# A change to a kernel

A Trainium2 kernel in raw Bass. Each change is traced through the code before it is run; then its result is given, and at the end why.

## The inputs

From the reference program:

~~~python
kernel_name = 'mk_gps_d1_gnn_r8_305a37'
~~~

The reference program's inputs, by name, type and shape:

~~~text
x: float32 [12500, 256]
src: int32 [200000]
dst: int32 [200000]
L0_gnn_weight: float32 [256, 256]
L0_gnn_attn_l: float32 [4, 64]
L0_gnn_attn_r: float32 [4, 64]
L0_mix_Wq: float32 [256, 256]
L0_mix_Wk: float32 [256, 256]
L0_mix_Wv: float32 [256, 256]
L0_mix_Wm: float32 [256, 256]
L0_mix_W1: float32 [512, 512]
L0_mix_W2: float32 [512, 256]
L0_mix_g1: float32 [256]
L0_mix_b1: float32 [256]
L0_mix_g2: float32 [256]
L0_mix_b2: float32 [256]
L0_ffn_sW1: float32 [256, 256]
L0_ffn_sb1: float32 [256]
L0_ffn_sW2: float32 [256, 128]
L0_ffn_sb2: float32 [128]
L0_ffn_sW3: float32 [128, 256]
L0_ffn_sb3: float32 [256]
L0_ffn_eW1: float32 [4, 256, 128]
L0_ffn_eb1: float32 [4, 128]
L0_ffn_eW2: float32 [4, 128, 64]
L0_ffn_eb2: float32 [4, 64]
L0_ffn_eW3: float32 [4, 64, 256]
L0_ffn_eb3: float32 [4, 256]
L0_ffn_gW: float32 [256, 4]
L0_ffn_gb: float32 [4]
~~~

## The kernel

This version passes the check below. Parts that the changes do not touch are left out, as marked.

~~~python
from contextlib import ExitStack
import concourse.bass as bass
from concourse import mybir
F32 = mybir.dt.float32
F32R = mybir.dt.float32r
I32 = mybir.dt.int32
ALU = mybir.AluOpType
ACT = mybir.ActivationFunctionType
AXX = mybir.AxisListType.X
N_NODES = 12500
C = 256
HEADS, HEAD_CH = 4, 64
MIX_HEADS, MIX_CH = 8, 32
EXPERTS, TOPK = 4, 2
LN_EPS, ATT_EPS = 1e-5, 1e-6
P = 128
R = 125
T = 4
GR = R * T
NG = N_NODES // GR
CK = C // P
BANK = 512
XT_W = C + HEADS
XA_W = XT_W + HEADS
KX_W = C + 2
KD_STEP = P + 16
W_AT, W_TOTAL = {}, 0
for _name, _chunks, _cols in (("Wq", 2, 256), ("W1", 4, 512), ("W2", 4, 256), ("sW1", 2, 256), ("sW2", 2, 128),
                              ("sW3", 1, 256), ("eW1", 8, 128), ("eW2", 4, 128), ("eW3", 2, 256)):
    W_AT[_name] = (W_TOTAL, _cols)
    W_TOTAL += _chunks * _cols
SEMAPHORES = (
# ... lines 33 to 44 stand in the diff
    ctx = ExitStack()
    with ctx:
        def sb(name, shape, dt=F32, stack=ctx):
            return stack.enter_context(nc.sbuf_tensor(name, shape, dt))
        S = {name: ctx.enter_context(nc.semaphore("s_" + name)) for name in SEMAPHORES}
        def due(count):
            return not isinstance(count, int) or count > 0
        table_xt = nc.dram_tensor("table_xt", [N_NODES, XT_W], F32)
# ... lines 53 to 58 stand in the diff
            return t[:].rearrange("p j n -> p (j n)")
        src_rows = A["src"][0:N_NODES].rearrange("(g p j) -> g p j", p=R, j=T)
# ... lines 61 to 70 left out
        b2_bc = sb("b2_bc", [R, C])
# ... lines 72 to 75 left out
        e2_bias = sb("e2_bias", [P, 2])
        beats = sb("beats", [R, EXPERTS, 2, EXPERTS])
# ... lines 78 to 84 stand in the diff
        rs = [sb(f"rs_{n}", [R, T]) for n in "xmyzv"]
        nm = [sb(f"nm_{n}", [R, T]) for n in "xmyzv"]
# ... lines 87 to 92 stand in the diff
        attn_bc = sb("attn_bc", [P, 2, C], stack=ctx0)
# ... lines 94 to 101 stand in the diff
        w_raw = sb("w_raw", [P, W_TOTAL], stack=ctx1)
        wk_hi = sb("wk_hi", [P, CK, C], F32R, stack=ctx1)
# ... lines 104 to 106 left out
        x1T_hi = [sb(f"x1T_hi{n}", [P, CK, GR], F32R, stack=ctx1) for n in range(2)]
        x1T_lo = [sb(f"x1T_lo{n}", [P, CK, GR], F32R, stack=ctx1) for n in range(2)]
# ... lines 109 to 117 left out
        xn1 = [sb(f"xn1_{n}", [R, T, C], stack=ctx1) for n in range(2)]
        xr_hi = [sb(f"xr_hi{n}", [R, T, KX_W], F32R, stack=ctx1) for n in range(2)]
# ... lines 120 to 123 left out
        xts = [sb(f"xts{n}", [R, T, XT_W], stack=ctx1) for n in range(2)]
# ... lines 125 to 130 left out
        base = sb("base", [R, T, C])
        xmid = [sb(f"xmid{n}", [R, T, C]) for n in range(2)]
        scaleT = sb("scaleT", [P, GR], F32R)
        mT_hi = sb("mT_hi", [P, CK, GR], F32R)
        mT_lo = sb("mT_lo", [P, CK, GR], F32R)
        pad = sb("pad", [P, P])
        kden = sb("kden", [P, CK, T * KD_STEP])
        den_sel = sb("den_sel", [P, CK, T, P], F32R)
# ... lines 139 to 141 left out
        z_hi = sb("z_hi", [P, CK, GR], F32R)
        z_lo = sb("z_lo", [P, CK, GR], F32R)
        s1_hi = sb("s1_hi", [P, 2, GR], F32R)
        s1_lo = sb("s1_lo", [P, 2, GR], F32R)
        e1_hi = sb("e1_hi", [P, 4, GR], F32R)
        e1_lo = sb("e1_lo", [P, 4, GR], F32R)
        s2_hi = sb("s2_hi", [P, GR], F32R)
        s2_lo = sb("s2_lo", [P, GR], F32R)
        relu = [sb(f"relu{n}", [P, 2, GR]) for n in range(3)]
        gb_bc = sb("gb_bc", [R, EXPERTS])
        logitsT = sb("logitsT", [P, GR])
# ... lines 153 to 158 left out
        rank = sb("rank", [R, T, EXPERTS])
        top_e = sb("top_e", [R, T, EXPERTS])
# ... lines 161 to 166 stand in the diff
        def rowt(b, j):
            return psum[0:R, b + j // 2, (j % 2) * C:(j % 2 + 1) * C]
# ... lines 169 to 174 left out
        def split_mm(pe, out, w, x, first, last):
            (wh, wl), (xh, xl) = w, x
            pe.matmul(out, wh, xh, start=first, stop=False)
            pe.matmul(out, wh, xl, start=False, stop=False)
# ... lines 179 to 187 left out
        def dma16(v, par):
            return 16 * (v // 2 + 1) if isinstance(v, int) else 8 * (v - par) + 16
        def load_idx(sp, v, par):
            sp.dma_start(idx[par][:, 0, :], src_rows[v]).then_inc(S[f"idx{par}"], 16)
            sp.dma_start(idx[par][:, 1, :], dst_rows[v]).then_inc(S[f"idx{par}"], 16)
# ... lines 193 to 204 left out
        def enter_phase2(eng):
            eng.wait_ge(S["p1_pe"], 1)
            eng.wait_ge(S["p1_act"], 1)
            eng.wait_ge(S["p1_dve"], 1)
            eng.wait_ge(S["p1_pool"], 1)
            eng.wait_ge(S["tables"], 1)
        @block.sync
# ... lines 212 to 217 stand in the diff
            sp.dma_start(attn_bc[:, 0, :], A["L0_gnn_attn_r"].rearrange("h d -> (h d)").partition_broadcast(P)).then_inc(
                S["w_first"], 16)
            sp.dma_start(attn_bc[:, 1, :], A["L0_gnn_attn_l"].rearrange("h d -> (h d)").partition_broadcast(P)).then_inc(
                S["w_first"], 16)
            load_x(1, 1, "x")
            sp.wait_ge(S["xn1"], T)
            load_x(2, 0, "x")
            sp.wait_ge(S["zeroed"], 1)
            def load(to, of):
                sp.dma_start(to, of, allow_slow_non_contiguous=True).then_inc(S["w_later"], 16)
            load(wr("Wq", 2), rows_of("L0_mix_Wq"))
# ... lines 229 to 245 left out
            load(b2_bc[:], A["L0_mix_b2"].partition_broadcast(R))
# ... lines 247 to 251 left out
            def phase1(v, par):
                if not isinstance(v, int) or v + 3 < NG:
                    sp.wait_ge(S["xn1"], T * (v + 2))
                    load_x(v + 3, 1 - par, "x")
                elif v + 2 <= NG:
# ... lines 257 to 274 stand in the diff
                if c:
                    if due(i - 1):
                        sp.wait_ge(S["out"], i - 1)
                    sp.dma_start(out_rows[i - 2], flat(xmid[par])).then_inc(S[f"st{par}"], 16)
# ... lines 279 to 289 stand in the diff
        def _(pe):
            def transposes(src, b, done, norm=None, before=0):
                for j in range(T):
                    if norm is not None:
                        pe.wait_ge(S[norm], before + j + 1)
                    for c in range(CK):
                        last = pe.transpose(psum[:, b + c, j * R:(j + 1) * R], src[:, j, c * P:(c + 1) * P],
                                            ident[0:R, 0:R])
                last.then_inc(S[done], 1)
            def tile(t, c, j):
                return t[:, c, j * R:(j + 1) * R]
            def p1_transpose(v, par):
                if due(v):
                    pe.wait_ge(S["x1T"], v)
                transposes(xn1[par], 0, "x1t", "xn1", T * v)
            def p1_k(v, par):
                pe.wait_ge(S["x1T"], v + 1)
# ... lines 307 to 313 left out
            def p1_table(v, par, pair):
                if due(2 * v + pair):
                    pe.wait_ge(S["xts"], 2 * v + pair)
# ... lines 317 to 321 left out
                last.then_inc(S["xt_mm"], 1)
            def p1_kx(v, par, pair, first=False, last=False):
                if pair == 0:
                    pe.wait_ge(S["k_split"], v + 1)
                    pe.wait_ge(S["x_split"], v + 1)
                for j in (2 * pair, 2 * pair + 1):
                    for q in range(CK):
                        end = split_mm(pe, psum[:, 6 + q, 0:KX_W],
                                       (k_hi[par][:, j, q * P:(q + 1) * P], k_lo[par][:, j, q * P:(q + 1) * P]),
                                       (xr_hi[par][:, j, :], xr_lo[par][:, j, :]),
# ... lines 332 to 334 left out
            def phase1(v, par, kx=True, more=True):
                p1_k(v, par)
                if more:
                    p1_transpose(v + 1, 1 - par)
                for pair in range(2):
                    p1_table(v, par, pair)
                    if kx:
                        p1_kx(v - 1, 1 - par, pair, first=isinstance(v, int) and v == 1)
            def hidden(name, chunk, o, b, x, n=CK):
                for c in range(n):
                    last = split_mm(pe, colT(b), (wslice(w_hi, name, chunk + c, o * P, P),
# ... lines 346 to 357 stand in the diff
                for j in range(T):
                    for q in range(CK):
# ... lines 360 to 364 left out
            pe.wait_ge(S["w_split1"], 1)
# ... lines 366 to 368 left out
            phase1(NG - 1, (NG - 1) % 2, more=False)
# ... lines 370 to 372 left out
                    last = pe.matmul(psum[:, 0, o:o + 1], wslice(w_raw, "W1", 2 + c, o * P, P), b1_col[:, c:c + 1],
                                     start=c == 0, stop=c == CK - 1)
# ... lines 375 to 381 stand in the diff
                for q in range(CK):
                    last = pe.transpose(psum[:, 4 + c, q * P:(q + 1) * P], kx[:, q, c * P:(c + 1) * P], ident[:])
            last.then_inc(S["kxt_mm"], 1)
            pe.wait_ge(S["kxT"], 1)
            for q in range(CK):
                for c in range(CK):
                    last = pe.matmul(psum[:, 1, q * P:(q + 1) * P], wv[:, c, q * P:(q + 1) * P],
# ... lines 389 to 395 stand in the diff
            last.then_inc(S["p1_pe"], 1)
            def w1_part(half, o, b, x):
                for c in range(CK):
                    k = 2 * half + c
                    last = split_mm(pe, colT(b), (wslice(w_hi, "W1", k, o * P, P), wslice(w_lo, "W1", k, o * P, P)),
                                    (x[0][:, c, :], x[1][:, c, :]), k == 0, k == 3)
                return last
            def w2_pair(i, pair, c):
# ... lines 404 to 406 left out
                if c:
                    if pair == 1:
                        pe.wait_ge(S["e1_relu"], 4 * (i - 2) + 1)
                    elif due(2 * (i - 1)):
                        pe.wait_ge(S["s1_relu"], 2 * (i - 1))
                for j in (2 * pair, 2 * pair + 1):
                    for k in range(4):
                        last = split_mm(pe, rowt(0, j), (tile(h_hi, k, j), tile(h_lo, k, j)),
# ... lines 415 to 421 stand in the diff
                    for j in range(T):
                        last = pe.transpose(psum[:, 5, j * R:(j + 1) * R], scale_rows[:, j, :], ident[0:R, 0:R])
                    last.then_inc(S["scale_t"], 1)
                def logits_of_z():
                    for c in range(CK):
                        pe.matmul(colT(1), gate_w[:, c, 0, :], z_hi[:, c, :], start=c == 0, stop=False)
                        last = pe.matmul(colT(1), gate_w[:, c, 1, :], z_lo[:, c, :], start=False, stop=c == CK - 1)
                    return last
                def hidden_of_xn():
                    w1_part(0, 0, 4, xT)
                    w1_part(0, 1, 5, xT)
                if b:
# ... lines 434 to 441 stand in the diff
                        w1_part(1, o, 4 + o, mT).then_inc(S["h_mm"], 1)
                if c:
                    if not b:
                        if due(i - 1):
                            pe.wait_ge(S["y"], i - 1)
                    transposes(row_z, 0, "zt", "z_norm", T * (i - 2))
# ... lines 448 to 457 stand in the diff
                    if b:
                        if due(4 * (i - 1) + 2):
# ... lines 460 to 463 left out
                    hidden("sW1", 0, 0, 5, zT).then_inc(S["s1_mm"], 1)
                    logits_of_z().then_inc(S["lg_mm"], 1)
                    hidden("sW1", 0, 1, 0, zT).then_inc(S["s1_mm"], 1)
                if a and not started:
# ... lines 468 to 478 stand in the diff
                            pe.wait_ge(S["s1_relu"], 2 * (i - 2) + 1)
                            for j in range(T):
# ... lines 481 to 483 left out
                        hidden("eW1", 2 * e, 0, 1 + e, zT).then_inc(S["e1_mm"], 1)
# ... lines 485 to 498 left out
                if c:
# ... lines 500 to 503 left out
                    hidden("sW2", 0, 0, 4, (s1_hi, s1_lo)).then_inc(S["s2_mm"], 1)
# ... lines 505 to 521 left out
                if a:
# ... lines 523 to 527 left out
                    pe.wait_ge(S["qz"], i + 1)
                    for j in range(T):
# ... lines 530 to 532 left out
                        if j % 2:
                            last.then_inc(S["m_mm"], 1)
# ... lines 535 to 538 left out
                if c:
# ... lines 540 to 554 left out
                    last.then_inc(S["out_mm"], 1)
# ... lines 556 to 562 left out
            phase2(NG + 1, (NG + 1) % 2, a=False, b=False)
        @block.scalar
        def _(act):
            def normalize(out, src, which, done):
                for j in range(T):
                    act.activation(out[:, j, :], src(j), ACT.Identity, bias=nm[which][:, j:j + 1],
                                   scale=rs[which][:, j:j + 1]).then_inc(S[done], 1)
            def p1_norm(v, par):
                act.wait_ge(S["rs_x1"], v + 1)
                if due(v - 1):
                    act.wait_ge(S["x1t"], v - 1)
                if due(v - 1):
                    act.wait_ge(S["x_split"], v - 1)
                normalize(xn1[par], lambda j: xb[par][:, j, :], LX[par], "xn1")
            def p1_copyT(v, par):
# ... lines 578 to 583 stand in the diff
                if due(v - 1):
                    act.wait_ge(S["k_split"], v - 1)
                act.activation(kf[par][:], rows4(2), ACT.Exp).then_inc(S["k_exp"], 1)
                if more >= 1:
                    p1_copyT(v + 1, 1 - par)
                for pair in range(2):
                    act.wait_ge(S["xt_mm"], 2 * v + pair + 1)
                    if pair == 0:
                        if due(2 * dma16(v - 2, par)):
                            act.wait_ge(S[f"tab{par}"], 2 * dma16(v - 2, par))
                    act.activation(als[par][:, 2 * pair:2 * pair + 2, :], psum[0:R, 4:6, XT_W:XA_W], ACT.Copy)
                    act.activation(xts[par][:, 2 * pair:2 * pair + 2, :], psum[0:R, 4:6, 0:XT_W],
                                   ACT.Copy).then_inc(S["xts"], 1)
                if more >= 2:
# ... lines 598 to 605 left out
            for v in range(NG - 3, NG):
                phase1(v, v % 2, more=NG - 1 - v)
# ... lines 608 to 612 left out
                if v == NG - 1:
                    for c in range(CK):
                        act.activation(wslice(w_hi, "W1", 2 + c), wslice(w_raw, "W1", 2 + c), ACT.Identity,
# ... lines 616 to 632 stand in the diff
            act.wait_ge(S["p1_pe"], 1)
            act.activation(g_hi[:], psum[:, 5, :].rearrange("p (q n) -> p q n", q=CK),
                           ACT.Copy).then_inc(S["g_hi"], 1)
            act.drain().then_inc(S["p1_act"], 1)
            def relu_split(out, hi, b, bias, count, mm, done):
                if due(count):
                    act.wait_ge(S[mm], count)
                act.activation(out, colT(b), ACT.Relu, bias=bias)
                act.activation(hi, colT(b), ACT.Relu, bias=bias).then_inc(S[done], 1)
            def copy_scales(i):
                if due(i - 1):
                    act.wait_ge(S["scale_t"], i - 1)
                act.activation(scaleT[:], colT(5), ACT.Copy).then_inc(S["scaleT"], 1)
            def soft_exp(i, a, c):
                act.wait_ge(S["soft_sub"], i + 1)
                part = slice(0 if c else 1, 2 if a else 1)
                act.activation(soft_e[:, part, :, :], soft[:, part, :, :], ACT.Exp).then_inc(S["soft_exp"], 1)
            def phase2(i, par, a=True, b=True, c=True, started=False):
                if b:
# ... lines 652 to 662 stand in the diff
                    if due(i - 2):
                        act.wait_ge(S["zt"], i - 2)
                    normalize(row_z, lambda j: xmid[par][:, j, :], LZ, "z_norm")
# ... lines 666 to 668 left out
                for o in range(2):
# ... lines 670 to 672 left out
                    if c and o == 0:
                        if due(i - 1):
                            act.wait_ge(S["zt"], i - 1)
                        act.activation(z_hi[:], colT(0, 2), ACT.Copy).then_inc(S["z_hi"], 1)
                if b:
                    if due(2 * (i - 2)):
                        act.wait_ge(S["e1_lo"], 2 * (i - 2))
# ... lines 680 to 689 stand in the diff
                    for o in range(2):
                        relu_split(relu[2][:, o, :], s1_hi[:, o, :], 5 if o == 0 else 0, s1_bias[:, o:o + 1],
                                   2 * (i - 2) + o + 1, "s1_mm", "s1_relu")
                        if o == 0:
                            act.wait_ge(S["lg_mm"], i - 1)
                            act.activation(logitsT[:], colT(1), ACT.Copy).then_inc(S["lg"], 1)
# ... lines 696 to 716 left out
                if a:
                    for q in range(CK):
                        act.wait_ge(S["q_den"], 2 * i + q + 1)
                        act.activation(z_hi[:, q, :], qf[:, q, :], ACT.Copy).then_inc(S["qz_hi"], 1)
                if c:
# ... lines 722 to 726 left out
                    for q in range(2):
                        if due(2 * (i - 2) + q + 1):
                            act.wait_ge(S["e2_mm"], 2 * (i - 2) + q + 1)
                        act.activation(relu[0][:, q, :], colT(2 + q), ACT.Relu,
# ... lines 731 to 733 left out
                    for q in range(2):
                        if due(2 * (i - 2) + q + 1):
                            act.wait_ge(S["e2g"], 2 * (i - 2) + q + 1)
# ... lines 737 to 743 stand in the diff
            enter_phase2(act)
            phase2(0, 0, b=False, c=False, started=True)
            phase2(1, 1, c=False)
            phase2(2, 0)
            steps(act, phase2, 3, NG)
            phase2(NG, NG % 2, a=False)
            phase2(NG + 1, (NG + 1) % 2, a=False, b=False)
        @block.vector
        def _(dve):
            tt, ts, stt = dve.tensor_tensor, dve.tensor_scalar, dve.scalar_tensor_tensor
            def stats(which, tiles, src):
                for j in tiles:
                    dve.bn_stats(bn[which % 4][:, j, :], src(j))
            def aggregate(which, done):
                dve.drain()
                for j in range(T):
                    last = dve.bn_aggr(mv[which][:, j, :], bn[which % 4][:, j, :])
                last.then_inc(S[done], 1)
            def p1_stats(v, par):
                dve.drain()
                if due(dma16(v, par)):
                    dve.wait_ge(S[f"x{par}"], dma16(v, par))
                if due(v - 1):
                    dve.wait_ge(S["rs_x1"], v - 1)
# ... lines 768 to 783 left out
            tt(wx_lo[:], wx_raw[:], wx_hi[:], ALU.subtract).then_inc(S["w_split1"], 1)
            def p1_lowT(v, par):
                dve.wait_ge(S["x1T_hi"], v + 1)
                tt(x1T_lo[par][:], colT(0, 2), x1T_hi[par][:], ALU.subtract).then_inc(S["x1T"], 1)
            def phase1(v, par, more=2):
                if due(v - 1):
                    dve.wait_ge(S["kx"], v - 1)
                dve.wait_ge(S["xn1"], T * (v + 1))
                if isinstance(v, int) and v < 2:
                    dve.wait_ge(S["xr_ones"], 1)
                dve.tensor_copy(xr_hi[par][:, :, 0:C], xn1[par][:]).then_inc(S["xr_hi"], 1)
# ... lines 795 to 799 left out
                stt(kf[par][:], rows4(2), 1.0, kf[par][:], ALU.add, ALU.max).then_inc(S["kf"], 1)
# ... lines 801 to 810 left out
            def small_constants():
# ... lines 812 to 820 left out
                dve.wait_ge(S["zeroed"], 1)
# ... lines 822 to 824 left out
                for n, at in ((0, EXPERTS), (1, 0)):
                    tt(gate_w[:, :, n, at:at + EXPERTS], gw_raw[:], gate_w[:, :, 0, 0:EXPERTS], ALU.subtract)
# ... lines 827 to 831 left out
                ts(w2_nmean[:], w2_nmean[:], -1.0 / C, None, ALU.mult).then_inc(S["w2_mean"], 1)
                tt(out_bias[64:64 + EXPERTS + 1, :], ob_raw[64:64 + EXPERTS + 1, :], ob_hi[64:64 + EXPERTS + 1, :],
                   ALU.subtract)
            def second_parts(n):
                dve.wait_ge(S["w_hi"], n + 1)
                lo, hi = plain_parts[n]
                tt(w_lo[:, lo:hi], w_raw[:, lo:hi], w_hi[:, lo:hi], ALU.subtract).then_inc(S["w_lo"], 1)
                if n == 1:
# ... lines 840 to 855 stand in the diff
                    dve.wait_ge(S["qz_hi"], 2 * i)
                ts(qf[:], colT(6, 2), 0.0, None, ALU.min).then_inc(S["q_min"], 1)
# ... lines 858 to 866 stand in the diff
                else:
# ... lines 868 to 871 left out
            dve.memset(kden[:], 0.0)
# ... lines 873 to 879 stand in the diff
            per = MIX_HEADS // CK
            for q in range(CK):
                for d in (0, 64):
                    at = kden[:, q, :].rearrange("p (j n) -> p j n", j=T)[:, :, d + q * per:d + (q + 1) * per]
                    ts(at, head_mask[:, 0:P:MIX_CH].unsqueeze(1).broadcast_to([P, T, per]), kx[:, q, C:C + 1], None,
                       ALU.mult)
            dve.wait_ge(S["kv_mm"], 1)
            for q in range(CK):
# ... lines 888 to 893 stand in the diff
                    tt(den_sel[:, q, j, :].rearrange("p (h n) -> p h n", h=per),
                       ident[:, rows[0]:rows[0] + per].unsqueeze(2).broadcast_to([P, per, MIX_CH]),
                       ident[:, rows[1]:rows[1] + per].unsqueeze(2).broadcast_to([P, per, MIX_CH]), ALU.add)
            dve.wait_ge(S["g_hi"], 1)
            tt(g_lo[:], psum[:, 5, :].rearrange("p (q n) -> p q n", q=CK), g_hi[:],
               ALU.subtract).then_inc(S["g_split"], 1)
            dve.drain().then_inc(S["p1_dve"], 1)
            def soft_chain_in(i, par, a, c):
                if a:
                    dve.wait_ge(S[f"gath{par}"], 8 * dma16(i, par))
                    tt(soft[:, 1, :, :], ag[par][:], xg[par][:, :, C:C + HEADS], ALU.add)
# ... lines 905 to 918 left out
                tt(s, s, m.unsqueeze(3).broadcast_to(s.shape), ALU.subtract).then_inc(S["soft_sub"], 1)
# ... lines 920 to 944 left out
            def top_weights(i):
# ... lines 946 to 962 left out
                tt(scale_rows[:, :, 32:32 + EXPERTS], top_e[:], top_hi[:], ALU.subtract).then_inc(S["gate_rows"], 1)
            def one_over_den(i):
                dve.wait_ge(S["den"], i + 1)
                rden = psum[:, 6, P:P + R]
                ts(rden, psum[:, 6, 0:R], ATT_EPS, None, ALU.add)
# ... lines 968 to 972 left out
                tt(rdenT[64:P, 0:R], psum[64:P, 6, P:P + R], rdenT[64:P, 0:R], ALU.subtract).then_inc(S["den_rows"], 1)
            def y_stats_end(i):
                if due(2 * i):
                    dve.wait_ge(S["w2"], 2 * i)
# ... lines 977 to 984 stand in the diff
                dve.drain()
                if due(v):
                    dve.wait_ge(S["base"], v)
                for h in range(HEADS):
                    for j in range(T):
# ... lines 990 to 996 stand in the diff
                        last.then_inc(S["gnn"], 1)
                    dve.drain()
            def phase2(i, par, a=True, b=True, c=True, more=True, started=False):
                if b:
                    residual(i - 1, 1 - par, (0,))
                    if due(i):
                        dve.wait_ge(S["mT_hi"], i)
                    tt(mT_lo[:], colT(0, 2), mT_hi[:], ALU.subtract).then_inc(S["mT"], 1)
                    graph_layer(i - 1, 1 - par)
                if c:
                    if due(i - 1):
                        dve.wait_ge(S["z_hi"], i - 1)
# ... lines 1009 to 1016 stand in the diff
                    soft_chain_in(i, par, a, c)
# ... lines 1018 to 1024 left out
                if b:
                    if due(2 * i - 1):
                        dve.wait_ge(S["w2"], 2 * i - 1)
                    if due(i - 1):
                        dve.wait_ge(S["rs_y"], i - 1)
                    stats(LY, (0, 1), lambda j: rowt(0, j))
                if b and not c:
                    y_stats_end(i)
                if a:
                    for q in range(CK):
                        dve.wait_ge(S["dx"], 2 * i + q + 1)
                        rows = qf[:, q, :].rearrange("p (j n) -> p j n", j=T)
                        tt(rows, rows, psum[:, 6 + q, :].rearrange("p (j n) -> p j n", j=T)[:, :, 0:R],
                           ALU.mult).then_inc(S["q_den"], 1)
                    for q in range(CK):
                        dve.wait_ge(S["qz_hi"], 2 * i + q + 1)
                        last = tt(z_lo[:, q, :], qf[:, q, :], z_hi[:, q, :], ALU.subtract)
# ... lines 1042 to 1049 stand in the diff
                    if due(i - 1):
                        dve.wait_ge(S["gb"], i - 1)
                    for q in range(2):
                        tt(relu[0][:, q, :], relu[0][:, q, :], colT(4 + q), ALU.mult).then_inc(S["e2g"], 1)
                if a:
                    if due(i):
                        dve.wait_ge(S["rs_m"], i)
                    for pair in range(2):
                        dve.wait_ge(S["m_mm"], 2 * i + pair + 1)
                        stats(LM, (2 * pair, 2 * pair + 1), lambda j: rowt(6, j))
                    aggregate(LM, "mv_m")
# ... lines 1061 to 1066 left out
                if b:
                    if due(i):
                        dve.wait_ge(S["rs_y"], i)
                    if due(dma16(i - 3, 1 - par)):
                        dve.wait_ge(S[f"st{1 - par}"], dma16(i - 3, 1 - par))
# ... lines 1072 to 1076 left out
                    if due(i):
                        dve.wait_ge(S["base"], i)
                    tt(xmid[1 - par][:], xmid[1 - par][:], base[:], ALU.add).then_inc(S["xmid"], 1)
# ... lines 1080 to 1088 left out
                if c:
                    if due(i - 1):
                        dve.wait_ge(S["out_mm"], i - 1)
                    tt(xmid[par][:], xmid[par][:], rows4(2), ALU.add).then_inc(S["out"], 1)
            enter_phase2(dve)
            dve.wait_ge(S["masks"], 1)
# ... lines 1095 to 1098 left out
            phase2(2, 0)
            steps(dve, phase2, 3, NG - 1)
            phase2(NG - 1, (NG - 1) % 2, more=False)
            phase2(NG, NG % 2, a=False)
            phase2(NG + 1, (NG + 1) % 2, a=False, b=False)
        @block.gpsimd
        def _(pool):
            ptt, pts = pool.tensor_tensor, pool.tensor_scalar
            def rstd(which, mvs, count, done, plus_one=None):
                if due(count):
                    pool.wait_ge(S[mvs], count)
                ptt(veps[which][:], mv[which][:, :, 1], eps[:], ALU.add)
                pts(nmean[which][:], mv[which][:, :, 0], -1.0, None, ALU.mult)
                pool.drain()
# ... lines 1113 to 1119 stand in the diff
            pool.memset(eps[:], LN_EPS)
# ... lines 1121 to 1127 stand in the diff
            for n in range(2):
                pool.memset(xr_hi[n][:, :, C:C + 1].bitcast(F32), 1.0)
                pool.memset(xr_hi[n][:, :, C + 1:C + 2].bitcast(F32), 0.0)
                last = pool.memset(xr_lo[n][:, :, C:C + 2].bitcast(F32), 0.0)
            last.then_inc(S["xr_ones"], 1)
# ... lines 1133 to 1139 stand in the diff
                    pool.wait_ge(S["kx"], v - 1)
                ptt(xr_lo[par][:, :, 0:C], xn1[par][:], xr_hi[par][:, :, 0:C], ALU.subtract).then_inc(S["x_split"], 1)
                if more:
                    p1_rstd(v + 2, par)
                pool.wait_ge(S["k_hi"], v + 1)
                ptt(k_lo[par][:], kf[par][:], k_hi[par][:], ALU.subtract).then_inc(S["k_split"], 1)
# ... lines 1146 to 1152 left out
            for n, sign in ((0, 1), (1, -1)):
                last = pool.affine_select(out=beats[:, :, n, :], in_=beats[:, :, n, :], compare_op=ALU.is_gt, fill=0.0,
                                          base=0, pattern=[[sign, EXPERTS], [-sign, EXPERTS]], channel_multiplier=0)
# ... lines 1156 to 1171 stand in the diff
                for j in tiles:
                    pool.indirect_dma_start(xg[par][:, j, :], None, table_xt.ap(), bass.IndirectOffsetOnAxis(
# ... lines 1174 to 1176 left out
            def low(out, src, hi, done):
                ptt(out, src, hi, ALU.subtract).then_inc(S[done], 1)
            def phase2(i, par, a=True, b=True, c=True, more=True):
                ahead = a and more and b
                if a:
                    if not isinstance(i, int) or i > 1:
                        gathers(par, (2, 3))
                    else:
                        pool.wait_ge(S[f"idx{par}"], 2 * dma16(i, par))
# ... lines 1186 to 1195 left out
                if b:
                    if due(i):
                        pool.wait_ge(S["t"], i)
                    if due(i):
                        pool.wait_ge(S["gnn"], i)
                    if ahead:
                        pool.wait_ge(S[f"idx{1 - par}"], 2 * dma16(i + 1, 1 - par))
                    bv = base[:].rearrange("p j (h d) -> p j h d", h=HEADS)
                    ptt(bv, bv, gnn[:].unsqueeze(2).broadcast_to([R, T, HEADS, HEAD_CH]),
                        ALU.add).then_inc(S["base"], 1)
# ... lines 1206 to 1215 left out
                    low(s2_lo[:], relu[2][:, 0, :], s2_hi[:], "s2_lo")
                if b:
# ... lines 1218 to 1225 stand in the diff
                    rstd(LM, "mv_m", i + 1, "rs_m")
                if b:
                    if due(T * (i - 1)):
                        pool.wait_ge(S["z_norm"], T * (i - 1))
                    rstd(LZ, "mv_z", i, "rs_z")
            enter_phase2(pool)
            phase2(0, 0, b=False, c=False)
            phase2(1, 1, c=False)
            phase2(2, 0)
            steps(pool, phase2, 3, NG - 1)
            phase2(NG - 1, (NG - 1) % 2, more=False)
            phase2(NG, NG % 2, a=False)
            phase2(NG + 1, (NG + 1) % 2, a=False, b=False)
# ... lines 1239 to 1256 left out
~~~

## The check

Each version is built for the chip and then run in the instruction-level simulator with its race detector on. The run must end, and the outputs must be finite and agree with the reference within bounds. A version can fail by a data race, a semaphore race, a deadlock, NaN or inf, wrong values, a read of memory that it has not written, or a refusal by the build. The simulator fills memory that was never written with NaN and refuses most reads of bytes that still belong to an earlier tile. The race detector takes semaphore waits and drains, with what follows from them, as order. Queue order serves between TensorE's matmuls and transposes, except in the row-tile case below; on another engine it does not order a compute instruction's write after an earlier compute instruction's read, whatever the distance. It also counts as data races, when nothing orders them, two engines on one PSUM bank and 32-partition quadrant, reads included; two matmuls from different row tiles of one tiling mode into one bank and quadrant; and two Pool instructions in which different Q7 cores both read or both write the same 16 partitions, the cores being counted from each operand's start partition. A wait on an engine's compute instruction covers its earlier compute instructions. Most reads of SBUF or PSUM bytes last written under another tensor's name are refused, padding included.

## Change 1, to the kernel above

~~~diff
--- before.py
+++ after.py
@@ -33,12 +33,12 @@
     "base", "den", "den_rows", "dx", "e1_lo", "e1_mm", "e1_relu", "e2_hi", "e2_lo", "e2_mm", "e2_relu", "e2g",
     "g_hi", "g_split", "gate_rows", "gates", "gath0", "gath1", "gb", "gnn", "gw", "h_lo", "h_mm", "h_relu", "hb_mm", "ident", "lg", "lg_mm", "lt_mm",
     "idx0", "idx1", "k_exp", "k_hi", "k_mm", "k_split", "kf", "kvT", "kv_mm", "kx", "kxT", "kxs", "kxt_mm", "mT",
-    "mT_hi", "m_mm", "m_norm", "masks", "mt", "mv_m", "mv_x", "mv_x1", "mv_y", "mv_z", "out", "out_mm", "p1_act",
-    "p1_dve", "p1_pe", "p1_pool", "q", "q_den", "q_exp", "q_min", "q_mm", "qz", "qz_hi", "rs_m", "rs_x", "rs_x1", "rs_y",
+    "mT_hi", "m_mm", "m_norm", "masks", "mt", "mv_m", "mv_x1", "mv_y", "mv_z", "out", "out_mm", "p1_act",
+    "p1_dve", "p1_pe", "p1_pool", "q", "q_den", "q_exp", "q_min", "q_mm", "qz", "qz_hi", "rs_m", "rs_x1", "rs_y",
     "rs_z", "s1_lo", "s1_mm", "s1_relu", "s2_lo", "s2_mm", "s2_relu", "scaleT", "scale_t", "soft_exp", "soft_sub",
     "st0", "st1", "t", "tab0", "tab1", "tables", "top_exp", "w2", "w2_mean", "w_first", "w_hi", "w_later", "w_lo",
-    "w_split1", "x0", "x1", "x1T", "x1T_hi", "x1t", "xT", "xT_hi", "x_norm", "x_split", "xmid", "xn1", "xr_hi",
-    "xr_ones", "xt2", "xt_mm", "xts", "y", "y0", "y1", "zT", "z_hi", "z_norm", "zeroed", "zt",
+    "w_split1", "xT_free", "xl0", "xl1", "xo0", "xo1", "x0", "x1", "x1T", "x1T_hi", "x1t", "x_split", "xmid", "xn1", "xr_hi",
+    "xr_ones", "xt_mm", "xts", "y", "y0", "y1", "zT", "z_hi", "z_norm", "zeroed", "zt",
 )
 FIRST_LOADS, LATER_LOADS = 4, 29
 def gps_layer(nc, A):
@@ -53,6 +53,9 @@
         table_al = nc.dram_tensor("table_al", [N_NODES, HEADS], F32)
         xt_rows = table_xt.ap().rearrange("(g p j) n -> g p (j n)", p=R, j=T)
         al_rows = table_al.ap().rearrange("(g p j) n -> g p (j n)", p=R, j=T)
+        xT_hi_rows = nc.dram_tensor("xT_hi_table", [NG, P, CK * GR], F32).ap()
+        xT_lo_rows = nc.dram_tensor("xT_lo_table", [NG, P, CK * GR], F32).ap()
+        rn_rows = nc.dram_tensor("rn_table", [NG, R, 2 * T], F32).ap()
         x_rows = A["x"].rearrange("(g p j) n -> g p (j n)", p=R, j=T)
         out_rows = A["out"].rearrange("(g p j) n -> g p (j n)", p=R, j=T)
         def flat(t):
@@ -78,7 +81,8 @@
         neg_half = sb("neg_half", [R, T])
         eps = sb("eps", [R, T])
         scale_rows = sb("scale_rows", [R, T, P])
-        rs1 = [sb(f"rs1_{n}", [R, T]) for n in range(2)]
+        rn1 = [sb(f"rn1_{n}", [R, 2, T]) for n in range(2)]
+        rn2 = [sb(f"rn2_{n}", [R, 2, T]) for n in range(2)]
         xb = [sb(f"xb{n}", [R, T, C]) for n in range(2)]
         bn = [sb(f"bn_{n}", [R, T, 6]) for n in "xmyz"]
         mv = [sb(f"mv_{n}", [R, T, 2]) for n in "xmyzv"]
@@ -87,6 +91,8 @@
         veps = [sb(f"veps_{n}", [R, T]) for n in "xmyzv"]
         nmean = [sb(f"nmean_{n}", [R, T]) for n in "xmyzv"]
         LX, LM, LY, LZ = (0, 4), 1, 2, 3
+        for n in range(2):
+            nm[LX[n]] = rn1[n][:, 1, :]
         ctx0 = ExitStack()
         wk_raw = sb("wk_raw", [P, CK, C], stack=ctx0)
         wx_raw = sb("wx_raw", [P, CK, XA_W], stack=ctx0)
@@ -94,8 +100,8 @@
         attn_prod = sb("attn_prod", [P, 2, CK, C], stack=ctx0)
         ctx0.close()
         row_n = sb("row_n", [R, T, C])
-        xT_hi = sb("xT_hi", [P, CK, GR], F32R)
-        xT_lo = sb("xT_lo", [P, CK, GR], F32R)
+        xT_hi0 = sb("xT_hi0", [P, CK, GR], F32R)
+        xT_lo0 = sb("xT_lo0", [P, CK, GR], F32R)
         qf = sb("qf", [P, CK, GR])
         idx = [sb(f"idx{n}", [R, 2, T], I32) for n in range(2)]
         ctx1 = ExitStack()
@@ -161,6 +167,8 @@
         top_s = sb("top_s", [R, T])
         top_hi = sb("top_hi", [R, T, EXPERTS], F32R)
         gnn = sb("gnn", [R, T, HEAD_CH])
+        xT_hi = [xT_hi0, sb("xT_hi1", [P, CK, GR], F32R)]
+        xT_lo = [xT_lo0, sb("xT_lo1", [P, CK, GR], F32R)]
         psum = ctx.enter_context(nc.psum_tensor("psum", [P, 8, BANK], F32))
         def colT(b, n=None):
             return psum[:, b, 0:GR] if n is None else psum[:, b:b + n, 0:GR]
@@ -212,6 +220,16 @@
         def _(sp):
             def load_x(v, par, prefix):
                 sp.dma_start(flat(xb[par]), x_rows[v]).then_inc(S[f"{prefix}{par}"], 16)
+            def store_xT(v, par):
+                sp.wait_ge(S["x1T"], v + 1)
+                sp.dma_start(xT_hi_rows[v], flat(x1T_hi[par]).bitcast(F32)).then_inc(S[f"xo{par}"], 16)
+                sp.dma_start(xT_lo_rows[v], flat(x1T_lo[par]).bitcast(F32)).then_inc(S[f"xo{par}"], 16)
+                sp.dma_start(rn_rows[v], flat(rn1[par])).then_inc(S[f"xo{par}"], 16)
+            def load_xT(v, par):
+                sp.dma_start(flat(xT_hi[par]).bitcast(F32), xT_hi_rows[v]).then_inc(S[f"xl{par}"], 16)
+                sp.dma_start(flat(xT_lo[par]).bitcast(F32), xT_lo_rows[v]).then_inc(S[f"xl{par}"], 16)
+            def load_rn(v, par):
+                sp.dma_start(flat(rn2[par]), rn_rows[v]).then_inc(S[f"y{par}"], 16)
             load_x(0, 0, "x")
             sp.dma_start(wk_raw[:], rows_of("L0_mix_Wk")).then_inc(S["w_first"], 16)
             sp.dma_start(wx_raw[:, :, 0:C], rows_of("L0_gnn_weight")).then_inc(S["w_first"], 16)
@@ -257,18 +275,33 @@
                     sp.wait_ge(S["xn1"], T * (v + 2))
                     load_x((v + 3) % 2, (v + 3) % 2, "y")
                     load_idx(sp, (v + 3) % 2, (v + 3) % 2)
+                if isinstance(v, int) and v == NG - 3:
+                    sp.wait_ge(S["xo0"], 3 * dma16(NG - 3, 0))
+                    load_xT(0, 0)
+                    load_rn(0, 0)
+                if isinstance(v, int) and v == NG - 2:
+                    sp.wait_ge(S["xo1"], 3 * dma16(NG - 2, 1))
+                    load_rn(1, 1)
+                if not isinstance(v, int) or v + 1 < NG:
+                    store_xT(v + 1, 1 - par)
                 sp.wait_ge(S["xts"], 2 * (v + 1))
                 sp.dma_start(xt_rows[v], flat(xts[par])).then_inc(S[f"tab{par}"], 16)
                 sp.dma_start(al_rows[v], flat(als[par])).then_inc(S[f"tab{par}"], 16)
+            store_xT(0, 0)
             steps(sp, phase1, 0, NG - 5)
             for v in range(NG - 5, NG):
                 phase1(v, v % 2)
             sp.wait_ge(S["tab0"], 32 * ((NG + 1) // 2))
             sp.wait_ge(S["tab1"], 32 * (NG // 2))
             sp.nop().then_inc(S["tables"], 1)
+            sp.wait_ge(S["xo0"], 3 * dma16(NG - 1, 0))
             enter_phase2(sp)
+            load_xT(1, 1)
             sp.dma_start(gb_bc[:], A["L0_ffn_gb"].partition_broadcast(R)).then_inc(S["gw"], 16)
-            def phase2(i, par, a=True, c=True, more=True):
+            def phase2(i, par, a=True, c=True, more=True, next_xT=True):
+                if next_xT:
+                    sp.wait_ge(S["xT_free"], i)
+                    load_xT(i + 1, 1 - par)
                 if a and more:
                     sp.wait_ge(S[f"gath{par}"], 8 * dma16(i, par))
                     load_idx(sp, i + 2, par)
@@ -279,11 +312,12 @@
                 if a and more:
                     sp.wait_ge(S["t"], i + 1)
                     load_x(i + 2, par, "y")
-            phase2(0, 0, c=False)
+                    load_rn(i + 2, par)
+            phase2(0, 0, c=False, next_xT=False)
             phase2(1, 1, c=False)
             steps(sp, phase2, 2, NG - 2)
             for i in range(NG - 2, NG + 2):
-                phase2(i, i % 2, a=i < NG, more=False)
+                phase2(i, i % 2, a=i < NG, more=False, next_xT=i + 1 < NG)
             sp.wait_ge(S["st0"], 16 * ((NG + 1) // 2))
             sp.wait_ge(S["st1"], 16 * (NG // 2))
         @block.tensor
@@ -346,12 +380,10 @@
                                                   wslice(w_lo, name, chunk + c, o * P, P)),
                                     (x[0][:, c, :], x[1][:, c, :]), c == 0, c == n - 1)
                 return last
-            def p2_transpose_x(i):
-                transposes(row_n, 2, "xt2", "x_norm", T * i)
-            def p2_q(i):
-                pe.wait_ge(S["xT"], i + 1)
+            def p2_q(i, par):
+                pe.wait_ge(S[f"xl{par}"], 2 * dma16(i, par))
                 for q in range(CK):
-                    last = hidden("Wq", 0, q, 6 + q, (xT_hi, xT_lo))
+                    last = hidden("Wq", 0, q, 6 + q, (xT_hi[par], xT_lo[par]))
                 last.then_inc(S["q_mm"], 1)
             def p2_den(i):
                 pe.wait_ge(S["q"], i + 1)
@@ -375,7 +407,6 @@
             last.then_inc(S["hb_mm"], 1)
             for pair in range(2):
                 p1_kx(NG - 1, (NG - 1) % 2, pair, last=True)
-            p2_transpose_x(0)
             pe.wait_ge(S["kxs"], 1)
             pe.wait_ge(S["xts"], 2 * NG)
             for c in range(CK):
@@ -389,7 +420,7 @@
                                      kxT[:, c, q * P:(q + 1) * P], start=c == 0, stop=c == CK - 1)
             last.then_inc(S["kv_mm"], 1)
             pe.wait_ge(S["w_lo"], 2)
-            p2_q(0)
+            p2_q(0, 0)
             pe.wait_ge(S["kvT"], 1)
             for q in range(CK):
                 last = pe.matmul(psum[:, 5, q * C:(q + 1) * C], kvT[:, q, :], wm[:, q, :], start=True, stop=True)
@@ -415,7 +446,8 @@
                                         (wslice(w_hi, "W2", k), wslice(w_lo, "W2", k)), k == 0, k == 3)
                 last.then_inc(S["w2"], 1)
             def phase2(i, par, a=True, b=True, c=True, started=False):
-                xT, mT, zT = (xT_hi, xT_lo), (mT_hi, mT_lo), (z_hi, z_lo)
+                xT, mT, zT = (xT_hi[par], xT_lo[par]), (mT_hi, mT_lo), (z_hi, z_lo)
+                xT_old = (xT_hi[1 - par], xT_lo[1 - par])
                 def transpose_scales():
                     if due(i - 1):
                         pe.wait_ge(S["gate_rows"], i - 1)
@@ -434,8 +466,8 @@
                     if due(i - 1):
                         pe.wait_ge(S["y"], i - 1)
                     transposes(row_n, 0, "mt", "m_norm", T * (i - 1))
-                    w1_part(0, 2, 6, xT)
-                    w1_part(0, 3, 7, xT)
+                    w1_part(0, 2, 6, xT_old)
+                    w1_part(0, 3, 7, xT_old).then_inc(S["xT_free"], 1)
                     if due(i):
                         pe.wait_ge(S["mT"], i)
                     for o in range(2):
@@ -448,10 +480,6 @@
                 if b:
                     for o in range(2, 4):
                         w1_part(1, o, 4 + o, mT).then_inc(S["h_mm"], 1)
-                if a and not started:
-                    if due(i - 2):
-                        pe.wait_ge(S["out"], i - 2)
-                    p2_transpose_x(i)
                 if c:
                     if due(i - 1):
                         pe.wait_ge(S["zT"], i - 1)
@@ -468,11 +496,10 @@
                     if b:
                         if due(4 * (i - 1) + 4):
                             pe.wait_ge(S["h_relu"], 4 * (i - 1) + 4)
-                    p2_q(i)
-                if c:
-                    if not a:
-                        if due(i - 2):
-                            pe.wait_ge(S["out"], i - 2)
+                    p2_q(i, par)
+                if c:
+                    if due(i - 2):
+                        pe.wait_ge(S["out"], i - 2)
                     pe.wait_ge(S["lg"], i - 1)
                     for e in range(EXPERTS):
                         if e == 2:
@@ -578,6 +605,8 @@
                 act.wait_ge(S["x1t"], v + 1)
                 if due(2 * (v - 1)):
                     act.wait_ge(S["xt_mm"], 2 * (v - 1))
+                if due(3 * dma16(v - 2, par)):
+                    act.wait_ge(S[f"xo{par}"], 3 * dma16(v - 2, par))
                 act.activation(x1T_hi[par][:], colT(0, 2), ACT.Copy).then_inc(S["x1T_hi"], 1)
             def phase1(v, par, more=2):
                 act.wait_ge(S["k_mm"], v + 1)
@@ -616,17 +645,9 @@
                                        scale=g1_col[:, c:c + 1])
                 lo, hi = plain_parts[v - (NG - 3)]
                 act.activation(w_hi[:, lo:hi], w_raw[:, lo:hi], ACT.Copy).then_inc(S["w_hi"], 1)
-            def p2_norm_x(i, par):
-                act.wait_ge(S["rs_x"], i + 1)
-                normalize(row_n, lambda j: xb[par][:, j, :], LX[par], "x_norm")
-            def p2_copy_xT(i):
-                act.wait_ge(S["xt2"], i + 1)
-                act.activation(xT_hi[:], colT(2, 2), ACT.Copy).then_inc(S["xT_hi"], 1)
             def p2_exp(i):
                 act.wait_ge(S["q_min"], i + 1)
                 act.activation(qf[:], qf[:], ACT.Exp).then_inc(S["q_exp"], 1)
-            p2_norm_x(0, 0)
-            p2_copy_xT(0)
             act.wait_ge(S["kxt_mm"], 1)
             act.activation(kxT[:], psum[:, 4:6, 0:C], ACT.Copy).then_inc(S["kxT"], 1)
             p2_exp(0)
@@ -652,11 +673,6 @@
                     if due(i):
                         act.wait_ge(S["mt"], i)
                     act.activation(mT_hi[:], colT(0, 2), ACT.Copy).then_inc(S["mT_hi"], 1)
-                if a and not started:
-                    if b:
-                        if due(i):
-                            act.wait_ge(S["mt"], i)
-                    p2_norm_x(i, par)
                 if c:
                     if due(i - 1):
                         act.wait_ge(S["rs_z"], i - 1)
@@ -680,10 +696,6 @@
                     for o in range(2, 4):
                         relu_split(relu[1][:, o - 2, :], h_hi[:, o, :], 4 + o, h_bias[:, o:o + 1],
                                    4 * (i - 1) + o + 1, "h_mm", "h_relu")
-                        if o == 2 and a:
-                            p2_copy_xT(i)
-                elif a and not started:
-                    p2_copy_xT(i)
                 if c:
                     if due(i - 2):
                         act.wait_ge(S["s2_lo"], i - 2)
@@ -737,7 +749,6 @@
                         act.activation(h_hi[:, q, :], relu[0][:, q, :], ACT.Copy).then_inc(S["e2_hi"], 1)
                 if a:
                     act.wait_ge(S["rs_m"], i + 1)
-                    act.wait_ge(S["xt2"], i + 1)
                     normalize(row_n, lambda j: rowt(6, j), LM, "m_norm")
                 if a and not c:
                     soft_exp(i, a, c)
@@ -840,16 +851,6 @@
                     for k in range(4):
                         stt(wslice(w_lo, "W2", k), wslice(w_raw, "W2", k), w2_nmean[:, k:k + 1],
                             wslice(w_hi, "W2", k), ALU.add, ALU.subtract)
-            def x_stats(v, par):
-                if due(dma16(v, par)):
-                    dve.wait_ge(S[f"y{par}"], dma16(v, par))
-                if due(v - 1):
-                    dve.wait_ge(S["rs_x"], v - 1)
-                stats(LX[par], range(T), lambda j: xb[par][:, j, :])
-                aggregate(LX[par], "mv_x")
-            def p2_lowT(i):
-                dve.wait_ge(S["xT_hi"], i + 1)
-                tt(xT_lo[:], colT(2, 2), xT_hi[:], ALU.subtract).then_inc(S["xT"], 1)
             def p2_feature(i):
                 dve.wait_ge(S["q_mm"], i + 1)
                 if due(2 * i):
@@ -858,9 +859,6 @@
                 dve.wait_ge(S["q_exp"], i + 1)
                 stt(qf[:], colT(6, 2), 0.0, qf[:], ALU.max, ALU.add).then_inc(S["q"], 1)
             for v in range(NG - 3, NG):
-                if v == NG - 1:
-                    dve.wait_ge(S["rs_x1"], NG)
-                    x_stats(0, 0)
                 phase1(v, v % 2, more=NG - 1 - v)
                 if v == NG - 3:
                     small_constants()
@@ -873,7 +871,6 @@
             for c in range(CK):
                 stt(wslice(w_lo, "W1", 2 + c), wslice(w_raw, "W1", 2 + c), g1_col[:, c:c + 1],
                     wslice(w_hi, "W1", 2 + c), ALU.mult, ALU.subtract)
-            p2_lowT(0)
             dve.wait_ge(S["hb_mm"], 1)
             dve.tensor_copy(h_bias[:], psum[:, 0, 0:4])
             dve.drain()
@@ -888,6 +885,7 @@
                 last = tt(kvT[:, q, :], psum[:, 1, q * P:(q + 1) * P], head_mask[:], ALU.mult)
             last.then_inc(S["kvT"], 1)
             p2_feature(0)
+            dve.wait_ge(S["xo0"], 3 * dma16(NG - 1, 0))
             for q in range(CK):
                 for j in range(T):
                     rows = [d + 16 * j + q * per for d in (0, 64)]
@@ -977,8 +975,11 @@
                 stats(LY, (2, 3), lambda j: rowt(0, j))
                 aggregate(LY, "mv_y")
             def residual(v, par, tiles):
+                if 0 in tiles:
+                    if due(2 * dma16(v, par)):
+                        dve.wait_ge(S[f"y{par}"], 2 * dma16(v, par))
                 for j in tiles:
-                    last = stt(base[:, j, :], xb[par][:, j, :], rs1[par][:, j:j + 1], b2_bc[:], ALU.mult, ALU.add)
+                    last = stt(base[:, j, :], xb[par][:, j, :], rn2[par][:, 0, j:j + 1], b2_bc[:], ALU.mult, ALU.add)
                 if T - 1 in tiles:
                     last.then_inc(S["t"], 1)
             def graph_layer(v, par):
@@ -990,7 +991,7 @@
                         part = xg[par][:, j, h * HEAD_CH:(h + 1) * HEAD_CH]
                         al = soft_e[:, 1, j, h:h + 1]
                         if h == 0:
-                            last = ts(gnn[:, j, :], part, al, nm[LX[par]][:, j:j + 1], ALU.mult, ALU.add)
+                            last = ts(gnn[:, j, :], part, al, rn2[par][:, 1, j:j + 1], ALU.mult, ALU.add)
                         else:
                             last = stt(gnn[:, j, :], part, al, gnn[:, j, :], ALU.mult, ALU.add)
                     if h == HEADS - 1:
@@ -1009,8 +1010,6 @@
                     tt(z_lo[:], colT(0, 2), z_hi[:], ALU.subtract).then_inc(S["zT"], 1)
                 if b:
                     residual(i - 1, 1 - par, (1, 2, 3))
-                if a and not started:
-                    p2_lowT(i)
                 if a and not started:
                     p2_feature(i)
                 if c:
@@ -1042,8 +1041,6 @@
                     last.then_inc(S["qz"], 1)
                 if b and c:
                     y_stats_end(i)
-                if a and more:
-                    x_stats(i + 1, 1 - par)
                 if c:
                     if due(2 * (i - 1)):
                         dve.wait_ge(S["e2_relu"], 2 * (i - 1))
@@ -1113,7 +1110,7 @@
                 ptt(rs[which][:], veps[which][:], neg_half[:], ALU.pow)
                 pool.drain()
                 if plus_one is not None:
-                    pts(plus_one[:], rs[which][:], 1.0, None, ALU.add)
+                    pts(plus_one, rs[which][:], 1.0, None, ALU.add)
                 ptt(nm[which][:], nmean[which][:], rs[which][:], ALU.mult).then_inc(S[done], 1)
             pool.memset(ident[:], 0.0)
             pool.memset(neg_half[:], -0.5)
@@ -1121,7 +1118,7 @@
             pool.drain()
             pool.affine_select(out=ident[:], in_=ident[:], compare_op=ALU.not_equal, fill=1.0, base=0,
                                pattern=[[-1, P]], channel_multiplier=1).then_inc(S["ident"], 1)
-            rstd(LX[0], "mv_x1", 1, "rs_x1")
+            rstd(LX[0], "mv_x1", 1, "rs_x1", plus_one=rn1[0][:, 0, :])
             pool.memset(ew2_raw, 0.0)
             pool.memset(gate_w[:].bitcast(F32), 0.0)
             pool.memset(out_bias[:].bitcast(F32), 0.0).then_inc(S["zeroed"], 1)
@@ -1133,7 +1130,9 @@
             def p1_rstd(v, par):
                 if due(T * (v - 1)):
                     pool.wait_ge(S["xn1"], T * (v - 1))
-                rstd(LX[par], "mv_x1", v + 1, "rs_x1")
+                if due(3 * dma16(v - 2, par)):
+                    pool.wait_ge(S[f"xo{par}"], 3 * dma16(v - 2, par))
+                rstd(LX[par], "mv_x1", v + 1, "rs_x1", plus_one=rn1[par][:, 0, :])
             def phase1(v, par, more=True):
                 pool.wait_ge(S["xr_hi"], v + 1)
                 if due(v - 1):
@@ -1156,16 +1155,7 @@
             last.then_inc(S["masks"], 1)
             phase1(1, 1)
             steps(pool, phase1, 2, NG - 3)
-            def rs_of_x(v, par):
-                if due(v - 1):
-                    pool.wait_ge(S["t"], v - 1)
-                if due(v - 1):
-                    pool.wait_ge(S["gnn"], v - 1)
-                rstd(LX[par], "mv_x", v + 1, "rs_x", plus_one=rs1[par])
             for v in range(NG - 3, NG):
-                if v == NG - 1:
-                    pool.wait_ge(S["xn1"], T * NG)
-                    rs_of_x(0, 0)
                 phase1(v, v % 2, more=v + 2 < NG)
             pool.drain().then_inc(S["p1_pool"], 1)
             def gathers(par, tiles):
@@ -1218,8 +1208,6 @@
                     if due(i - 1):
                         pool.wait_ge(S["y"], i - 1)
                     rstd(LY, "mv_y", i, "rs_y")
-                if a and more:
-                    rs_of_x(i + 1, 1 - par)
                 if a:
                     if due(T * i):
                         pool.wait_ge(S["m_norm"], T * i)
~~~

### Trace

**Step 1. The hunks in order.**
- Semaphores: mv_x, rs_x, x_norm, xT, xT_hi and xt2 go; xT_free, xl0/1 and xo0/1 come.
- DRAM: tables for xT_hi, xT_lo and rn (1/std + 1 and the negated mean term).
- SBUF: rs1 becomes rn1 and rn2, each two [R,2,T]. nm[0] and nm[4] become slices of rn1. xT_hi/xT_lo are doubled, the second pair after gnn.
- SP: store_xT, load_xT, load_rn, with waits on xo and xT_free.
- PE: the x transpose into banks 2-3 goes; p2_q waits on xl; w1_part uses xT_old; the `out` wait moves behind p2_q.
- ACT: p1_copyT waits on xo; p2_norm_x, p2_copy_xT and the xt2 wait go.
- DVE: x_stats and p2_lowT go; an xo0 wait precedes den_sel; residual waits on y at twice the count; rn2 is read.
- Pool: plus_one is an AP; p1_rstd waits on xo; rs_of_x goes.

**Step 2. Store counts.** NG = 25. `store_xT(0, 0)` runs once, then phase1(v) stores v+1 up to 24. Each store adds 48 to xo{par}. Even tiles 0 to 24 are 13 stores, 624 = 3*dma16(24,0). Odd tiles 1 to 23 are 12 stores, 576 = 3*dma16(23,1). At v=22 SP waits xo0 >= 3*16*12 = 576; tile 22 was stored in phase1(21), so the count is reachable. At v=23 xo1 >= 576 needs tile 23, stored in phase1(22). Both close.

**Step 3. Can stores and loads of the small buffers overlap?** ACT overwrites x1T_hi[par] for v after xo{par} reaches the count of v-2; v=2 gives 48, v=24 gives 576. DVE's x1T_lo follows x1T_hi. Pool's p1_rstd has the same wait before rn1[par] is rewritten, and `xn1` >= T*(v-1) covers ACT's bias reads of nm. Store v reads after `x1T` >= v+1, which follows x1T_hi, x1t, xn1 and rs_x1, so rn1 is complete. In the loop p1_rstd(v+2) computes 3*(8*(v-par)+16): 48 at v=0, right.

**Step 4. Could a wait on xo be met by the next store's increments?** Store v cannot issue before x1T v+1, and that needs the ACT and Pool waits for v-2 to have passed. All three DMAs of a store must land for the waited total, since no later increments exist. This matches the Trainium skill's "Why a DMA increments its semaphore by 16": only the full count says that data landed.

**Step 5. Deadlock in phase 1?** SP phase1(v) waits xn1 >= T*(v+2), then x1T >= v+2, then xts >= 2(v+1). Tile v+1's transposes and copy come before table(v) on PE and ACT (`p1_copyT(v + 1, 1 - par)` before the pair loop), so neither depends on the table store behind them. Pool phase1(22) waits xo0 for tile 22, issued in SP phase1(21). No cycle.

**Step 6. The y semaphores.** v=22 loads xb[1] on y1; v=23 loads xb[0] on y0. load_rn(0,0) at v=22 and load_rn(1,1) at v=23 bring both to 32 = 2*dma16(0,0) = 2*dma16(1,1). Later pairs follow `t` >= i+1. Does `t` cover graph_layer's reads of rn2[:,1]? In DVE phase2(i+1) the order is residual (0,), graph_layer(i), residual (1,2,3), and only the last increments t, so it covers them. The tile-0 wait has passed before any new increment. Removing x_stats' y wait leaves residual as the printed reader of xb in phase 2, and residual now has its own.

**Step 7. xT in phase 2.** xl0 reaches 32 from load_xT(0,0), xl1 32 after enter_phase2. p2_q(2) wants 64: SP phase2(1) waits xT_free >= 1, then load_xT(2,0). PE phase2(1) raised it on `w1_part(0, 3, 7, xT_old)`, the printed last use of tile 0's pair. PE phase2(i) raises the count to i. A middle trip i=10 loads tile 11 into xT[1], after tile 9's use. i=23 loads tile 24; 24 to 26 load none. hidden_of_xn uses xT[par]; its call is in left-out lines. Accumulation into banks 4 and 5 is finished by the mT parts of the next trip, which fits tile i.

**Step 8. Phase 2 progress.** SP phase2(i) blocks on t i+1, from DVE phase2(i+1), whose inputs are tile i+1's xT (loaded at the head of SP phase2(i)) and tile i's x (loaded at the tail of phase2(i-2)). PE's xT_free i+1 comes near the start of its phase2(i+1). No wait points back.

**Step 9. Waits lost with removed blocks.** p2_transpose_x carried `out` >= i-2, guarding banks 2-3 against DVE's `rows4(2)` read. The wait now stands before the e1 matmuls into banks 1+e; printed writes between are banks 0, 1, 5, 6, 7. The xT wait went before p2_q(i): banks 6-7 were last read by ACT's h_relu, waited at 4(i-1)+4. p2_q(0) follows kxs and kxT. ACT's row_n write lost xt2, but mT_hi's `mt` wait earlier in that trip covers PE's row_n reads; trip 0 has no reader. Pool's base add keeps `t` and `gnn`.

**Step 10. Operand legality.** The DMAs go F32 to F32 through bitcast, so SP needs no cast. Memsets already write F32R tensors that way before matmuls. plus_one and nm are [R,T] APs. rn2[:, 0, j:j+1] is a [R,1] scalar. DRAM shapes agree: CK*GR = 1000, 2*T = 8.

**Step 11. Reused SBUF.** xT_hi0/lo0 lie over ctx0 buffers last read at the start of phase 1. xT_hi1/lo1 lie in late space and are first written after enter_phase2. Stores still read x1T after PE is done: DVE waits xo0 = 624 before den_sel, and SP had waited xo1 = 576 before issuing store 24, so both pairs are covered. The same question stands for kden's memset, before that wait, and ACT's g_hi, which waits only p1_pe. Counting from base, kden spans about 22800 to 27424, while w_raw alone is 26624 and wk_hi 2048 precede x1T, if nothing stands in the left-out lines ahead of base. The place of g_hi is left out. No printed line shows an overlap.

**Step 12. Space.** Two 4000-byte buffers are added in the late region, plus small ones; the total cannot be formed.

**Step 13. Weighing.** No certain fault follows from the printed lines. The riskiest new access is the DMA read of x1T[0] for tile 24 while phase-2 buffers begin to be written. It is closed for den_sel by `dve.wait_ge(S["xo0"], 3 * dma16(NG - 1, 0))`, and for g_hi only by a layout not printed. A pass is expected, with a data race there as the main alternative.

Verdict before the run: it passes the check (chance of passing: 66 in 100).

### Result

The version passed the check. It also gave the right result on a Trainium2 chip.

## Why change 1 passed

A near version failed with a data race:

~~~text
RaceCondition: Single-core race (core 0)
WRITE(den_sel) without proper synchronization with prior op READ(x1T_hi0) that updates s_xo0 to 592, but this WRITE only waited on s_xo0 >= 576. The prior op is SDMA packets on HWDGE queue of SP (qSPDynamicHW) engines 0,1,2,3,4,5,6,7,8,9,10,11,12,13,14,15 (#186 on engine 0).
Prior Instruction I-215 :  SP DMACopy wait:S[s_x1T]>=25 out=[dt.float32@xT_hi_table_set+3072000:[[1000, 128], [1, 1000]]] in=[dt.float32@x1T_hi0_set:[[1000, 128], [1, 1000]]] queue=qSPDynamicHW mode=Copy oob_is_err=True cce_op=AluOpType.bypass single_packet=False ant_dge_precooked=True  update:S[s_xo0]+=16
[cut]
~~~

From that version to this one:

~~~diff
--- before.py
+++ after.py
@@ -886,4 +886,5 @@
             last.then_inc(S["kvT"], 1)
             p2_feature(0)
+            dve.wait_ge(S["xo0"], 3 * dma16(NG - 1, 0))
             for q in range(CK):
                 for j in range(T):
~~~

The riskiest access is the store of tile 24. It is a DMA that still reads `x1T_hi0` and `x1T_lo0` after PE and DVE have finished with them, while phase-2 tensors on the same bytes begin to be written. `den_sel` is written before `enter_phase2(dve)`, and SP's own xo0 wait comes only after SP has raised `tables`, so that wait does not guard it.

`dve.wait_ge(S["xo0"], 3 * dma16(NG - 1, 0))` asks for 3 * 16 * 13 = 624, the full count of 13 even stores. It covers the odd tiles too, because SP waits xo1 >= 576 before it issues store 24.

The near version lacks only that line, and its message names the pair: WRITE(den_sel) against READ(x1T_hi0), by the DMA waiting `s_x1T` >= 25. That DMA takes s_xo0 from 576 to 592, while the write was covered only to 576. That cover likely comes from ACT's `p1_copyT` wait for tile 22, 3 * dma16(22, 0) = 576. The x1T_lo and rn stores bring the count to 624.

The rule comes from the check: off TensorE, only semaphore waits, drains and what follows from them order engine accesses. The Trainium skill's DMA page adds that only a transfer's full increment means its data has landed. The passing version also ran correctly on a chip; no chip result is shown for the near version.

The trace in hindsight. The forecast was right. Step 11 decided it: it found that stores still read x1T after PE is done, and closed `den_sel` with the xo0 = 624 wait and the earlier xo1 = 576 wait. Recounted: 13 even stores give 624, 12 odd give 576; w_raw is 6656 * 4 = 26624 bytes; kden ends at 27424 from base and den_sel would end at 31520.

Step 11 left g_hi open because its place is left out, and step 12 could not form the space total. The result settles both: no race was reported and the build had room. Steps 7 and 9 rested partly on left-out lines of phase 2, such as the call of hidden_of_xn.

To carry over. When a change adds DMA stores on SP that read a buffer whose bytes later tensors reuse, check that every early compute writer of those bytes is ordered after the stores' completion, by its own wait for a full semaphore count or through another engine's, also where that writer runs before the phase barrier.
